# A change to a kernel

A Trainium2 kernel in Tile. Each change is traced through the code before it is run; then its result is given, and at the end why.

## The inputs

From the reference program:

~~~python
kernel_name = 'mk_gnn_resnorm_d1_gnn_r8_d3ed68'
~~~

The reference program's inputs, by name, type and shape:

~~~text
x: float32 [12500, 256]
src: int32 [212500]
dst: int32 [212500]
L0_gnn_W_gc: float32 [256, 256]
L0_gnn_b_gc: float32 [256]
L0_gnn_W_res: float32 [256, 256]
L0_gnn_b_res: float32 [256]
L0_gnn_Wg: float32 [256, 64]
L0_gnn_bg: float32 [64]
L0_gnn_w1: float32 [64, 256, 512]
L0_gnn_b1: float32 [64, 512]
L0_gnn_w2: float32 [64, 512, 256]
L0_gnn_b2: float32 [64, 256]
L0_gnn_gamma: float32 [256]
L0_gnn_beta: float32 [256]
~~~

## The kernel

This version passes the check below. Parts that the changes do not touch are left out, as marked.

~~~python
import heapq
from contextlib import ExitStack
import concourse.bass as bass
import concourse.tile as tile
from concourse import mybir
from concourse._compat import with_exitstack
F32 = mybir.dt.float32
F16 = mybir.dt.float16
BF16 = mybir.dt.bfloat16
I32 = mybir.dt.int32
U32 = mybir.dt.uint32
AF = mybir.ActivationFunctionType
ALU = mybir.AluOpType
AX = mybir.AxisListType
PSUM = bass.MemoryType.PSUM
DRAM = bass.MemoryType.DRAM
P = 128
N = 12500
D = 256
H = 512
E = 64
# ... lines 22 to 24 left out
NT = (N + P - 1) // P
NP = NT * P
RAG = N - (NT - 1) * P
# ... lines 28 to 32 left out
GR = 12
HG = 14
HC = HG * GR
HE = HC * P
# ... lines 37 to 39 left out
UG = HG + NL
MC = UG * GR
# ... lines 42 to 47 left out
NC = MC + SC
# ... lines 49 to 56 left out
NPW = 2 * NP // PW
# ... lines 58 to 60 left out
NOWHERE = 2 * NP
# ... lines 62 to 64 left out
H_STEP = (GR * P * N << 5) // M
L_STEP = (L * N << 5) // M
S_STEP = (SE * N << 5) // M
L_FROM = [(HE + b * BE) * N // M for b in range(NB)]
S_FROM = [(HE + b * BE + BL * L) * N // M for b in range(NB - 1)]
# ... lines 70 to 74 left out
        return L_FROM[b] + ((L_STEP * i) >> 5)
    b, i = divmod(g - UG, SB)
    return S_FROM[b] + ((S_STEP * i) >> 5)
def first_node(g):
    return min(max(center(g) - SL, 0), N - W)
def last_node(g):
    return min(center(g) + SL, N - W)
TD = max((last_node(g + 1) + W - 1) // P - first_node(g) // P + 1 for g in range(0, NG, 2))
TU = 16
TOKENS = [
    64, 62, 56, 45, 45, 44, 42, 41, 40, 40, 38, 38, 38, 37, 37, 36,
    35, 34, 33, 32, 31, 30, 30, 29, 28, 27, 26, 26, 25, 25, 24, 24,
# ... lines 87 to 93 stand in the diff
OUTSIDE = 1000000.0
GROUPS = [(t, 7) for t in range(0, 91, 7)] + [(91, 6)]
D2 = D + 2
LOADS = [(t, 8) for t in range(0, 96, 8)] + [(96, 1), (97, 1)]
DL = D + E
@with_exitstack
def gnn_moe_kernel(
    ctx: ExitStack,
    tc: tile.TileContext,
    x: bass.AP,
    src: bass.AP,
    dst: bass.AP,
    w_gc: bass.AP,
    w_res: bass.AP,
    b_gc: bass.AP,
    b_res: bass.AP,
    wg: bass.AP,
    bg: bass.AP,
    wpack: bass.AP,
    b2: bass.AP,
    gamma: bass.AP,
    beta: bass.AP,
    out: bass.AP,
):
    nc = tc.nc
    V, S, T, GP = nc.vector, nc.scalar, nc.tensor, nc.gpsimd
    DVE, SP = mybir.EngineType.DVE, mybir.EngineType.SP
    dram = ctx.enter_context(tc.tile_pool(name="dram", bufs=1, space=DRAM))
    const = ctx.enter_context(tc.tile_pool(name="const", bufs=1))
    h_d = dram.tile([N, D], F32, name="h_d")
    x2_d = dram.tile([N, D2], F32, name="x2_d")
    acc_d = dram.tile([1 + NPW, P, PW], F32, name="acc_d")
    early_d = dram.tile([NC2, P, 2, D], F32, name="early_d")
    z_d = dram.tile([NP + 4 * 2 * P, D], F32, name="z_d")
    def rows(t):
        return P if t < NT - 1 else RAG
    def whole(ap):
        return ap[: (NT - 1) * P].rearrange("(t p) d -> p t d", p=P)
    def part_of(ap, t0, n):
        if t0 < NT - 1:
            return whole(ap)[:, t0 : t0 + n]
        return ap[t0 * P : N].rearrange("(t p) d -> p t d", t=1)
    diff = const.tile([P, P], I32)
    GP.iota(diff, pattern=[[1, P]], base=0, channel_multiplier=-1)
    ident = const.tile([P, P], F32)
    V.tensor_scalar(ident, diff, 0.0, None, op0=ALU.is_equal)
    before = const.tile([P, P], BF16)
    V.tensor_scalar(before, diff, 0.0, None, op0=ALU.is_gt)
    below = const.tile([P, E], F32)
    V.tensor_scalar(below, diff[:, :E], 0.0, None, op0=ALU.is_lt)
# ... lines 144 to 147 left out
    lane_b = const.tile([P, P], BF16)
    GP.iota(
        lane_b, pattern=[[1, P]], base=0, channel_multiplier=0,
# ... lines 151 to 154 left out
    slots = const.tile([P, NSLOT], F16)
    GP.iota(
        slots, pattern=[[1, NSLOT]], base=0, channel_multiplier=0,
# ... lines 158 to 165 left out
    V.scalar_tensor_tensor(steps, ident, 0.5, steps, op0=ALU.mult, op1=ALU.add)
# ... lines 167 to 170 left out
    r_in = const.tile([P, NT], F32)
    deg_in = const.tile([P, NT + TD], F32)
    V.memset(deg_in, 0.0)
    def rsqrt(pool, o, d, tag=""):
        shape = [d.shape[0], d.shape[1]]
# ... lines 176 to 193 left out
    route = ctx.enter_context(tc.tile_pool(name="route", bufs=1))
# ... lines 195 to 197 left out
    snd = route.tile([P, NSLOT], BF16)
    slot, sorted_ = tables[:, 0], tables[:, 1]
    accp = ctx.enter_context(tc.tile_pool(name="acc", bufs=1))
    acc = accp.tile([P, 2 * NP], F32)
# ... lines 202 to 204 left out
    edge = edge_stack.enter_context(tc.tile_pool(name="edge", bufs=1))
    wcat = edge.tile([P, 4, DL], F32)
    bias = edge.tile([P, DL], F32)
    src_col = edge.tile([P, NC], I32)
    rel = edge.tile([P, NC], F32)
# ... lines 210 to 222 left out
    line = line_stack.enter_context(tc.tile_pool(name="line", bufs=1))
# ... lines 224 to 227 left out
    def early_row(c):
# ... lines 229 to 239 left out
        if c % 2:
            early["wait"].append((c, t))
    def stored():
        c, t = early["wait"].pop(0)
# ... lines 244 to 252 left out
    with ExitStack() as stack:
        one = stack.enter_context(tc.tile_pool(name="e_one", bufs=1))
        two = stack.enter_context(tc.tile_pool(name="e_two", bufs=2))
        ps1 = stack.enter_context(tc.tile_pool(name="e_ps1", bufs=1, space=PSUM))
        ps2 = stack.enter_context(tc.tile_pool(name="e_ps2", bufs=2, space=PSUM))
        hot_stack = stack.enter_context(ExitStack())
        sp = hot_stack.enter_context(tc.tile_pool(name="d_one", bufs=1))
        hp = hot_stack.enter_context(tc.tile_pool(name="d_hot", bufs=2))
# ... lines 261 to 298 left out
        last = HC - P
# ... lines 300 to 308 left out
        def columns(g):
# ... lines 310 to 527 left out
        T.matmul(deg, steps, s_sb, start=False, stop=True)
# ... lines 529 to 599 left out
    def squeeze(bit, a, n, q):
        by = 1 << bit
        lo = max(a, by)
# ... lines 603 to 614 left out
    with ExitStack() as stack:
        two = stack.enter_context(tc.tile_pool(name="h_two", bufs=2))
        ps2 = stack.enter_context(tc.tile_pool(name="h_ps2", bufs=2, space=PSUM))
# ... lines 618 to 621 left out
        held = []
# ... lines 623 to 637 left out
        for i, (t0, n) in enumerate(pieces):
            r = rows(t0)
            xt = xs[:r, t0 : t0 + n]
# ... lines 641 to 657 left out
        V.tensor_reduce(bad_s, bad, axis=AX.X, op=ALU.add)
# ... lines 659 to 669 left out
        with tc.If(unfit > 0):
            V.memset(acc, 0.0)
            def everywhere(e, n):
# ... lines 673 to 683 left out
                GP.indirect_dma_start(
# ... lines 685 to 687 left out
                    in_offset=bass.IndirectOffsetOnAxis(ap=s_c[:, :1], axis=0),
                )
                with tc.For_i(0, NT, 1) as t:
                    o_c = two.tile([P, P], F32, name="o_c")
                    V.tensor_scalar(o_c, lane, d_c, None, op0=ALU.is_equal)
                    V.tensor_scalar_add(d_c, d_c, float(-P))
                    p_c = ps2.tile([P, 4, P], F32, name="p_c")
                    for h in range(2):
                        T.matmul(
                            p_c[:, h], r_c[:, h * P : (h + 1) * P], o_c, start=True, stop=True
                        )
                    T.matmul(p_c[:, 2, 0:1], o_c, ones_f[:, 0:1], start=True, stop=True)
                    m = acc2[:, :, bass.ds(t * P, P)]
                    V.tensor_add(m, p_c[:, 0:2], m)
                    m = deg_in[:, bass.ds(t, 1)]
# ... lines 703 to 706 left out
            V.memset(rel[:, :HC], -1.0)
            V.memset(rel[:, MC:], -1.0)
            V.memset(fits[:, 0:1], 0.0)
            V.memset(fits[:, 1:2], -1.0)
            nc.sync.dma_start(
                acc_d[1:].rearrange("a p f -> p a f"), acc.rearrange("p (a f) -> p a f", f=PW)
            )
    line_stack.close()
    with ExitStack() as stack:
        ps3 = stack.enter_context(tc.tile_pool(name="s_ps3", bufs=2, space=PSUM))
        ps2 = stack.enter_context(tc.tile_pool(name="s_ps2", bufs=2, space=PSUM))
        ps1 = stack.enter_context(tc.tile_pool(name="s_ps1", bufs=1, space=PSUM))
        inner = stack.enter_context(ExitStack())
        one = inner.enter_context(tc.tile_pool(name="s_one", bufs=1))
        hp = inner.enter_context(tc.tile_pool(name="s_hot", bufs=5))
        two = inner.enter_context(tc.tile_pool(name="s_two", bufs=2))
        RR = 4
        ring = []
        for i in range(5):
            r = one.tile([P, RR, D2], F32, name=f"ring{i}")
            V.memset(r[:, :, D : D + 1], 1.0)
            V.memset(r[:, :, D + 1 :], 0.0)
            ring.append(r)
        again_ = []
        for i in range(2):
            r = one.tile([P, 2, D2], F32, name=f"again{i}")
            V.memset(r[:, :, D : D + 1], 1.0)
            V.memset(r[:, :, D + 1 :], 0.0)
            again_.append(r)
        factor = one.tile([P, SC], F32)
        spare = tables.rearrange("p a b c -> p (a b c)").bitcast(F32)
# ... lines 738 to 745 stand in the diff
            return min(LAG, max(1, (MC - 10 - t) // 12))
        def later(t, f, k=1):
            lag = lag_at(t)
            heapq.heappush(todo, (t + k * lag, len(given_at), f))
            given_at.append(t)
        given_at = []
        queue = {"gp": [], "pp": []}
        def take(name, t, f):
            queue[name].append(f)
            if len(queue[name]) == 1:
                later(t, f)
        def give(name, t):
            queue[name].pop(0)
            if queue[name]:
                later(t, queue[name][0])
# ... lines 761 to 766 left out
        laid_to = [HC]
        OR = 4
        turning, to_turn = [0], []
        def hold(t, f):
            to_turn.append(f)
            next_turn(t)
        def next_turn(t):
            while to_turn and turning[0] < 2:
                turning[0] += 1
                to_turn.pop(0)(t)
        def free_turn(t):
            turning[0] -= 1
            next_turn(t)
        o_of, o_last, row_last = {}, {}, {}
        p_of, s_of = {}, {}
        def one_hot(c):
            assert c < laid_to[0]
            u, j = divmod(c, OR)
            if j == 0:
                o_of[u] = hp.tile([P, OR, W], F32, name="o")
            o_last[u] = V.tensor_scalar(
                o_of[u][:, j], lane, rel[:, c : c + 1], None, op0=ALU.is_equal
            )
        def row(c):
# ... lines 791 to 793 left out
            i = GP.indirect_dma_start(
# ... lines 795 to 797 left out
                in_offset=bass.IndirectOffsetOnAxis(ap=src_col[:, c : c + 1], axis=0),
# ... lines 799 to 852 left out
        def numbers(g, s, t):
# ... lines 854 to 860 left out
            for i in range(2):
                V.tensor_scalar(
                    shift[:, i], lane, low[:, g - 1 + i : g + i], None, op0=ALU.is_equal
# ... lines 864 to 867 left out
            V.tensor_tensor(
                e, til[:, :, g - 1 : g + 1].rearrange("p i g -> p g i"),
                num.to_broadcast([P, 2, TD]), op=ALU.mult,
            )
            later(t, lambda t: hold(t, lambda t: turn(g, s, (shift, e), t)))
        def turn(g, s, deg, t):
            q = ps2.tile([P, 4 * P], F32, name="q")
            for h in range(2):
                T.transpose(q[:, h * P : (h + 1) * P], s[:, g % 2, h * P : (h + 1) * P], ident)
            if deg:
                shift, e = deg
                for i in range(2):
                    T.matmul(
                        q[:, 2 * P : 2 * P + TD], shift[:, i], e[:, i], start=i == 0, stop=i == 1
                    )
            later(t, lambda t: to_nodes(g, q, t))
        begins = {}
        begun = [0]
        added = {"main": 0, "again": UG}
        started = [-100]
        def to_nodes(g, q, t):
            which = "main" if g < UG else "again"
            if g % 4 == 0 or which not in begins:
                n = min(4 - g % 4, (UG if g < UG else NG) - g)
                _, r = nc.values_load_multi_w_load_instructions(
# ... lines 893 to 895 left out
                    max_val=N - W,
                    skip_runtime_bounds_check_because="n0_row is clamped where it is made",
                )
                begins[which] = g, r
            n0 = nc.s_assert_within(
                begins[which][1][g - begins[which][0]], first_node(g), last_node(g),
                skip_runtime_bounds_check_because="n0_row is clamped where it is made",
            )
            m = acc2[:, :, bass.ds(n0, W)]
            V.tensor_add(m, q[:, : 2 * P].rearrange("p (h n) -> p h n", h=2), m)
            if g % 2 == 0:
                free_turn(t)
                return
            k = first_node(g - 1) // P
            V.tensor_add(deg_in[:, k : k + TD], q[:, 2 * P : 2 * P + TD], deg_in[:, k : k + TD])
            free_turn(t)
            added[which] = g + 1
            ready = NT
            if added["main"] < UG:
                ready = first_node(added["main"]) // P
# ... lines 916 to 950 stand in the diff
            def scales(t):
                a = v["rsq_r"][:, :n]
                V.reciprocal(a, a)
                b = of("rsq_q", [P, 2])[:, :n]
                V.tensor_mul(b, a, a)
# ... lines 956 to 979 stand in the diff
                of("i8", [P, 2, 8], U32)
# ... lines 981 to 1054 stand in the diff
                    junk = of("junk", [P, E])
                    for k in range(2):
                        V.scalar_tensor_tensor(
                            junk[:r], lane[:r, :E], v["ix"][:r, i, k : k + 1], ahead[:r],
                            op0=ALU.is_equal, op1=ALU.mult, accum_out=v["rk"][:r, i, k : k + 1],
                        )
                give("pp", t)
                codes(t)
# ... lines 1063 to 1088 stand in the diff
                )
                lo = v["lo"][:r, i, k : k + 1]
                vals = two.tile([P, 2, P], BF16, name="vals", bufs=4)
                V.tensor_scalar(
                    vals[:r, 0], lane_b[:r], lo, float(P * (1 + t0 + i + k * NT)),
                    op0=ALU.is_equal, op1=ALU.mult,
                )
                V.tensor_scalar(
                    vals[:r, 1], lane_b[:r], lo, part[:r], op0=ALU.is_equal, op1=ALU.mult
# ... lines 1098 to 1110 stand in the diff
        def squeeze_all():
            steps_of = []
            for i in range(1, BITS):
                for a in range(0, L, 4 * P):
                    n = min(4 * P, L - a)
                    steps_of += squeeze(i, a, n, scratch[:NL, :n])
            for a in range(0, GR * P, 4 * P):
                v = slice(a, a + 4 * P)
                for k, to in enumerate(l_out):
                    q = scratch[:NL]
                    steps_of += [
                        lambda v=v, q=q, k=k: V.tensor_scalar(
                            q, l_w[:, v], 9, (1 << 14) - 1,
                            op0=ALU.arith_shift_right, op1=ALU.bitwise_and,
# ... lines 1125 to 1127 left out
                        lambda v=v, q=q, to=to: S.copy(to[:, v], q),
                    ]
            return steps_of
        def lay(j, which, t):
            squeezed[0] = True
            v = l_out[which]
            q = ps2.tile([P, 4 * P], F32, name="q").rearrange("p (a b) -> p a b", b=P)
            for i in range(4):
                T.transpose(
                    q[:, i, :NL], v[:, (j + i) * P : (j + i + 1) * P], ident[:NL, :NL]
                )
            at_row(t + 4, lambda t: laid(j, which, q, t))
        def laid(j, which, q, t):
            to = by_group((src_col, rel)[which][:, HC:MC])[:, :, j : j + 4].rearrange("p g a -> p a g")
            if which == 0:
                S.activation(to, q[:, :, :NL], AF.Copy, scale=fits[:, 0:1])
                free_turn(t)
            else:
                S.activation(
                    to, q[:, :, :NL], AF.Identity, scale=fits[:, 0:1], bias=fits[:, 1:2]
                )
                free_turn(t)
                if j == GR - 4:
                    for i in range(0, NL * GR, 4 * P):
                        at_row(t + 4 + i // P, lambda t, i=i: marks(i))
        def marks(i):
            c = HC + i
            n = min(4 * P, MC - c)
            laid_to[0] = c + n
            V.tensor_single_scalar(
                mark[:, i : i + n], rel[:, c : c + n], MARK - 0.5, op=ALU.is_gt
            )
            V.scalar_tensor_tensor(
                rel[:, c : c + n], mark[:, i : i + n], float(-MARK), rel[:, c : c + n],
                op0=ALU.mult, op1=ALU.add,
            )
        def at_row(c, f):
            heapq.heappush(todo, (c, len(given_at), f))
            given_at.append(c)
# ... lines 1167 to 1213 left out
        def look_up(k, wide, t):
# ... lines 1215 to 1220 left out
            at_row(t + 2, lambda t: factors(k, wide, p_r, t))
        def factors(k, wide, p_r, t):
            for i in range(2):
                c = 2 * k + i
                V.scalar_tensor_tensor(
                    wide[:, i * P : i * P + NT], lane[:, :NT], high[:, c : c + 1], p_r[:, i],
                    op0=ALU.is_equal, op1=ALU.mult, accum_out=factor[:, c : c + 1],
                )
            free_turn(t)
            for i in range(2):
                c = 2 * k + i
                V.tensor_scalar(
                    wide[:, i * P : (i + 1) * P], lane, rel[:, MC + c : MC + c + 1], None,
                    op0=ALU.is_equal,
                )
            at_row(t + 2, lambda t: scaled(k, wide, t))
        def scaled(k, wide, t):
            r = again_[k % 2]
            for i in range(2):
                c = 2 * k + i
                S.activation(r[:, i, :D], r[:, i, :D], AF.Copy, scale=factor[:, c : c + 1])
            at_row(t + 2, lambda t: sum_again(k, 0, wide, t))
        def sum_again(k, i, wide, t):
            g, j = divmod(2 * k + i, SR)
            T.matmul(
                p_again, wide[:, i * P : (i + 1) * P], again_[k % 2][:, i],
                start=j == 0, stop=j == SR - 1,
            )
            if j == SR - 1:
                at_row(t + 2, lambda t: out_of(UG + g, t))
            if i == 1 and k + 2 < NC2:
                at_row(max(t + 1, fetch_at[k + 2]), lambda t: fetch_again(k + 2, t))
            if i == 0:
                if j == SR - 1:
                    at_row(t + 4, lambda t: sum_again(k, 1, wide, t))
# ... lines 1256 to 1259 left out
        }):
            AHEAD = 12
            fetch(0)
            cleared([0, NPW // 2])
            for i in range(1, NPW // 2):
                at_row(20 + 20 * i, lambda t, i=i: cleared(
                    [j for j in (i, NPW // 2 + i) if j < NPW - 4]
                ))
            at_row(40, lambda t: nc.sync.dma_start(z_d[N:NP], acc_d[0][: NP - N, :D]))
            for i in range(2):
                at_row(50 + 10 * i, lambda t, i=i: nc.sync.dma_start(
                    z_d[NP + i * 4 * P : NP + (i + 1) * 4 * P].rearrange(
                        "(p r) d -> p (r d)", r=4
# ... lines 1273 to 1278 stand in the diff
            for c in range(MC):
                row(c)
                if c + AHEAD < MC:
                    one_hot(c + AHEAD)
                while todo and todo[0][0] <= c:
                    heapq.heappop(todo)[2](c)
            while todo:
# ... lines 1286 to 1304 stand in the diff
    over_n = route.tile([1, 1], I32)
    with ExitStack() as stack:
        one = stack.enter_context(tc.tile_pool(name="b_one", bufs=1))
        ps1 = stack.enter_context(tc.tile_pool(name="b_ps1", bufs=1, space=PSUM))
        junk = one.tile([E, E], F32)
        cnt = one.tile([E, 1], F32)
        V.scalar_tensor_tensor(
            junk, total[:E], 1.0, ident[:E, :E], op0=ALU.mult, op1=ALU.mult, accum_out=cnt
        )
        pos = one.tile([E, 2], F32)
        V.tensor_scalar(
            junk, total[:E], cnt, None, op0=ALU.is_gt, op1=ALU.add, accum_out=pos[:, 0:1]
        )
        V.scalar_tensor_tensor(
            junk, total[:E], cnt, below[:E], op0=ALU.is_equal, op1=ALU.mult,
# ... lines 1320 to 1322 left out
        perm = one.tile([E, E], F32)
        V.tensor_scalar(perm, lane[:E, :E], pos[:, 0:1], None, op0=ALU.is_equal)
        V.tensor_copy(pos[:, 0:1], part[:E])
        V.tensor_scalar_min(pos[:, 1:2], cnt, float(CAP))
        ord_p = ps1.tile([1, 2, E], F32)
        for k in range(2):
            T.matmul(ord_p[:, k], pos[:, k : k + 1], perm, start=True, stop=True)
        V.tensor_copy(exp_row, ord_p[:, 0])
        V.tensor_scalar_mul(exp8_row, ord_p[:, 0], float(RPE))
        V.tensor_copy(total[0:1], ord_p[:, 1])
    with ExitStack() as stack:
        wp = stack.enter_context(tc.tile_pool(name="w", bufs=3))
        one = stack.enter_context(tc.tile_pool(name="x_one", bufs=1))
        two = stack.enter_context(tc.tile_pool(name="x_two", bufs=2))
        ps1 = stack.enter_context(tc.tile_pool(name="x_ps1", bufs=1, space=PSUM))
        ps2 = stack.enter_context(tc.tile_pool(name="x_ps2", bufs=2, space=PSUM))
        REGS = 4
        def load(e):
            w = wp.tile([P, WROW], F32, name="w")
            nc.sync.dma_start(w, wpack[bass.ds(e, 1)].rearrange("a p f -> p (a f)"))
            bb = wp.tile([P, D], F32, name="bb")
            nc.sync.dma_start(bb, b2[bass.ds(e, 1)].to_broadcast([P, D]))
            return w, bb
        def overfull():
            room = one.tile([1, E], F32)
            at = 0
            for b in sorted(set(TOKENS), reverse=True):
                V.memset(room[:, at : at + TOKENS.count(b)], float(b * TU))
                at += TOKENS.count(b)
            V.tensor_tensor(room, total[0:1], room, op=ALU.is_gt)
            some = one.tile([1, 1], F32)
            V.tensor_reduce(some, room, axis=AX.X, op=ALU.add)
            V.tensor_copy(over_n, some)
        def gather(at, m):
            xg = []
            for k in range(0, m, P):
                r = min(P, m - k)
                k //= P
                g = two.tile([P, D2], F32, name="xg", bufs=16)
                GP.indirect_dma_start(
                    out=g[:r],
                    out_offset=None,
                    in_=x2_d,
                    in_offset=bass.IndirectOffsetOnAxis(ap=at[:r, 0, k : k + 1], axis=0),
                )
                xg.append(g[:r])
            return xg
        def turn(xg):
            xtp = ps1.tile([P, 2, 4 * P], F32, name="xtp")
            for k, g in enumerate(xg):
                r = g.shape[0]
                for c in range(2):
                    T.transpose(
                        xtp[:, c, k * P : k * P + r], g[:, c * P : (c + 1) * P], ident[:r, :r]
                    )
            m = k * P + r
            xT = two.tile([P, 2, 4 * P], F32, name="xT")
            V.tensor_copy(xT[:, :, :m], xtp[:, :, :m])
            return xT
        def hidden(w, xT, m):
            w1 = w[:, : 2 * H].rearrange("p (c h) -> p c h", h=H)
            h1 = two.tile([P, 4, 4 * P], F32, name="h1")
            for j in range(4):
                hp = ps2.tile([P, 4 * P], F32, name="hp", bufs=4)
                for c in range(2):
                    T.matmul(
                        hp[:, :m], w1[:, c, j * P : (j + 1) * P], xT[:, c, :m],
                        start=c == 0, stop=c == 1,
                    )
                S.activation(
                    h1[:, j, :m], hp[:, :m], AF.Gelu,
                    bias=w[:, 2 * H + 4 * D + j : 2 * H + 4 * D + j + 1],
                )
            return h1
        def gates_of(xg, second):
            gate = two.tile([P, 4], F32, name="gate", bufs=4)
            for k, g in enumerate(xg):
                r = g.shape[0]
                V.scalar_tensor_tensor(
                    gate[:r, k : k + 1], second[:r, k : k + 1], g[:, D + 1 :], g[:, D : D + 1],
                    op0=ALU.mult, op1=ALU.add,
                )
# ... lines 1405 to 1427 stand in the diff
                st = GP.indirect_dma_start(
                    out=z_d,
                    out_offset=bass.IndirectOffsetOnAxis(
                        ap=at[:r, 1, k : k + 1], axis=0
                    ),
                    in_=yo[:r],
                    in_offset=None,
                    compute_op=ALU.add,
                )
# ... lines 1437 to 1456 stand in the diff
            for j in range(k):
                m = (n - b + k - j - 1) // (k - j)
                parts.append((i, b, min(m * P, TOKENS[i] * TU - b * P)))
                b += m
        AHEAD = 3
        xg, given = {}, {}
# ... lines 1463 to 1478 stand in the diff
                        skip_runtime_bounds_check_because="exp8_row is an order of the experts",
# ... lines 1480 to 1495 stand in the diff
        def turned(q):
            i, b, m = parts[q]
            gate[q] = gates_of(xg[q], snd_sorted[:, i * RPE + b : i * RPE + b + 4])
            return turn(xg.pop(q))
        gate = {}
        snd_sorted = one.tile([P, NSLOT], F32)
# ... lines 1502 to 1507 stand in the diff
                    t0, n = LOADS[(q - 6) // 4]
                    r = rows(t0)
                    nc.sync.dma_start(xs[:r, t0 : t0 + n], part_of(x, t0, n))
                h1 = hidden(given[i][0], xT, m)
                if q + AHEAD < len(parts):
                    begin(q + AHEAD)
                if q + 1 < len(parts):
                    xT = turned(q + 1)
                outputs(*given[i], table(q), gate.pop(q), h1, m, f"expert{i}")
                if q == 16:
                    overfull()
        with tc.If(nc.values_load(over_n[0:1, 0:1]) > 0):
            for a in range(NT):
                r = rows(a)
                again = two.tile([P, D], F32, name="yo", bufs=6)
                nc.sync.dma_start(again[:r], x2_d[a * P : a * P + r, :D])
                nc.sync.dma_start(z_d[a * P : a * P + r], again[:r])
            with tc.For_i(0, E, 1) as e:
                w, bb = load(e)
                at = two.tile([P, 2, RPE], I32, name="at")
                V.tensor_copy(at, slot[:, :, bass.ds(e * RPE, RPE)])
                second = two.tile([P, RPE], F32, name="second")
                V.tensor_copy(second, snd[:, bass.ds(e * RPE, RPE)])
                for b in range(0, RPE, 4):
                    ab = at[:, :, b : b + 4]
                    g = gather(ab, 4 * P)
                    gb = gates_of(g, second[:, b : b + 4])
                    outputs(w, bb, ab, gb, hidden(w, turn(g), 4 * P), 4 * P, None)
    with ExitStack() as stack:
        one = stack.enter_context(tc.tile_pool(name="f_one", bufs=1))
        two = stack.enter_context(tc.tile_pool(name="f_two", bufs=2))
        zq = stack.enter_context(tc.tile_pool(name="f_z", bufs=1))
        ps1 = stack.enter_context(tc.tile_pool(name="f_ps1", bufs=1, space=PSUM))
        ps2 = stack.enter_context(tc.tile_pool(name="f_ps2", bufs=5, space=PSUM))
# ... lines 1542 to 1546 left out
        z3 = z_d[:NP].rearrange("(t p) d -> p t d", p=P)
# ... lines 1548 to 1552 left out
        S.activation(stat[:, 0, 0, 0:1], ones_f[:, 0:1], AF.Sqrt)
        def feature(t, h, n=1):
            u, i = divmod(t, 8)
            if t == NT - 1:
                u, i = u + 1, 0
            return homes[u][:, i : i + n, h * P : (h + 1) * P]
        for t0, n in [(0, 4), (4, 4)] + LOADS[1:]:
            r = rows(t0)
            u, i = (t0 // 8, t0 % 8) if t0 < NT - 1 else (len(homes) - 1, 0)
# ... lines 1562 to 1564 left out
            for b in range(0, n, 4) if t0 < NT - 2 else [-1]:
                for h in range(2):
                    q = ps2.tile([P, 4, P], F32, name="q")
                    at = 0
# ... lines 1569 to 1602 left out
        base = one.tile([P, 2], F32)
# ... lines 1604 to 1610 left out
        for g, units in enumerate(sets):
# ... lines 1612 to 1614 left out
            at = 0
            for u in units:
# ... lines 1617 to 1625 left out
                for i in range(0, n, 2):
                    k = min(2, n - i)
                    q = ps2.tile([P, 4, P], F32, name="q")
                    for j in range(k):
                        t = t0 + i + j
                        for h in range(2):
                            to, y = q[:r, 2 * j + h], feature(t, h)[:, 0, :r]
# ... lines 1633 to 1658 left out
            at = 0
            for u in units:
# ... lines 1661 to 1663 left out
                for i in range(n):
                    S.activation(
                        z[:, i], z[:, i], AF.Identity,
                        bias=m[:r, at : at + 1], scale=rs[:r, at : at + 1],
# ... lines 1668 to 1672 left out
def kernel(**inputs):
# ... lines 1674 to 1678 left out
    w2 = a["w2"].reshape(E, 4, P, D).transpose(0, 2, 1, 3).reshape(E, P, 4 * D)
    b1 = a["b1"].reshape(E, 4, P).transpose(0, 2, 1)
    given = {
# ... lines 1682 to 1708 left out
~~~

## The check

Each version is built for the chip and then run in the instruction-level simulator with its race detector on. The run must end, and the outputs must be finite and agree with the reference within bounds. A version can fail by a data race, a semaphore race, a deadlock, NaN or inf, wrong values, a read of memory that it has not written, or a refusal by the build. The simulator fills memory that was never written with NaN and refuses most reads of bytes that still belong to an earlier tile. Tile gives a tile its slot at its first write; tiles of one tag take their slots in the order in which the code first writes them, while other ready work may be reordered; a deadlock over slots is found when the kernel is built. The race detector takes semaphore waits and drains, with what follows from them, as order. Queue order serves between TensorE's matmuls and transposes, except in the row-tile case below; on another engine it does not order a compute instruction's write after an earlier compute instruction's read, whatever the distance. It also counts as data races, when nothing orders them, two engines on one PSUM bank and 32-partition quadrant, reads included; two matmuls from different row tiles of one tiling mode into one bank and quadrant; and two Pool instructions in which different Q7 cores both read or both write the same 16 partitions, the cores being counted from each operand's start partition. A wait on an engine's compute instruction covers its earlier compute instructions. Most reads of SBUF or PSUM bytes last written under another tensor's name are refused, padding included.

## Change 1, to the kernel above

~~~diff
--- before.py
+++ after.py
@@ -87,7 +87,6 @@
     24, 24, 23, 22, 22, 22, 21, 21, 21, 21, 20, 20, 19, 19, 19, 18,
     18, 18, 17, 16, 16, 16, 15, 15, 14, 14, 13, 13, 13, 13, 12, 11,
 ]
-TURN = 96
 RPE = CAP // P
 NSLOT = E * RPE
 WROW = 2 * H + 4 * D + 4
@@ -738,8 +737,19 @@
         tab = ps1.tile([P, NSLOT], F32, name="tab")
         banks = [ps1.tile([P, 4 * P], F32, name=f"bank{i}") for i in range(2)]
         gps = [b[:, :DL] for b in banks]
-        p_again = ps1.tile([P, D2], F32, name="p_again")
+        banks.append(ps1.tile([P, 4 * P], F32, name="bank2"))
+        p_again = banks[2][:, :D2]
+        gps.append(banks[2][:, :DL])
         pps = [b[:, DL : DL + 2 * E].rearrange("p (k e) -> p k e", e=E) for b in banks]
+        END = NT - 3
+        y_end = rel[:, HC : HC + 3 * DL].rearrange("p (i c) -> p i c", i=3)
+        spots = {"at": HC}
+        def spot(n, dt=F32):
+            a = spots["at"]
+            k = n // 2 if dt == BF16 else n
+            spots["at"] = a + k
+            v = src_col[:, a : a + k]
+            return v if dt == I32 else v.bitcast(dt)
         LAG = 11
         todo = []
         def lag_at(t):
@@ -916,35 +926,48 @@
             if added["again"] < NG:
                 ready = min(ready, first_node(added["again"]) // P)
             while begun[0] < NT:
-                n = 2 if begun[0] < NT - 2 else 1
+                n = 1 if begun[0] == 0 else 2 if begun[0] < END else 3
                 if begun[0] + n > ready:
                     break
                 at = max(t, started[0] + max(6, 2 * lag_at(t) + 2))
                 started[0] = at
-                if at > t:
+                if n < 3 and at > t:
                     at_row(at, lambda t, t0=begun[0], n=n: nodes(t0, n, t))
                 else:
                     nodes(begun[0], n, t)
                 begun[0] += n
         xts = {}
         def fetch(t0):
-            if t0 >= NT:
+            if t0 >= END:
                 return
-            n, r = (2, P) if t0 < NT - 2 else (1, rows(t0))
+            n = 2 if t0 else 1
             xts[t0] = two.tile([P, 2, D], F32, name="xt", bufs=3)
-            S.dma_start(xts[t0][:r, :n], x[t0 * P : t0 * P + (n - 1) * P + r].rearrange(
-                "(t p) d -> p t d", p=r))
+            S.dma_start(xts[t0][:, :n], x[t0 * P : (t0 + n) * P].rearrange("(t p) d -> p t d", p=P))
         def nodes(t0, n, t):
-            r = rows(t0)
-            fetch(t0 + n)
-            xt = xts.pop(t0)
+            last = n == 3
+            at_row(t + 12, lambda t: fetch(t0 + n))
             v = {}
-            d_in = two.tile([P, 2], F32, name="d_in")
-            d_in = d_in[:, :n]
+            def of(name, shape, dt=F32, bufs=None):
+                if last and shape[1] == 2:
+                    m = 1
+                    for k in shape[2:]:
+                        m *= k
+                    o = spot(3 * m, dt)
+                    if len(shape) == 3:
+                        o = o.rearrange("p (a b) -> p a b", a=3)
+                else:
+                    o = two.tile(shape, dt, name=name, bufs=bufs)
+                v[name] = o
+                return o
+            d_in = of("d_in", [P, 2])[:, :n]
             V.tensor_scalar_max(d_in, deg_in[:, t0 : t0 + n], 1.0)
-            def of(name, shape, dt=F32, bufs=None):
-                v[name] = two.tile(shape, dt, name=name, bufs=bufs)
-                return v[name]
+            def by_rows(to, of):
+                k = n if not last else 2
+                nc.sync.dma_start(
+                    to[t0 * P : (t0 + k) * P].rearrange("(t p) d -> p t d", p=P), of[:, :k]
+                )
+                if last:
+                    nc.sync.dma_start(to[(t0 + k) * P : N], of[:RAG, k])
             def square_root(t):
                 S.activation(of("rsq_r", [P, 2])[:, :n], d_in, AF.Sqrt)
                 later(t, scales)
@@ -956,24 +979,25 @@
                 V.tensor_mul(b, b, d_in)
                 V.tensor_scalar(b, b, -0.5, 1.5, op0=ALU.mult, op1=ALU.add)
                 V.tensor_mul(r_in[:, t0 : t0 + n], a, b)
+                if last:
+                    both_done(t)
+                    return
                 V.tensor_mul(of("root", [P, 2])[:, :n], d_in, r_in[:, t0 : t0 + n])
                 later(t, scale)
             def scale(t):
                 for i in range(n):
-                    S.activation(xt[:r, i], xt[:r, i], AF.Copy, scale=v["root"][:r, i : i + 1])
+                    S.activation(xt[:, i], xt[:, i], AF.Copy, scale=v["root"][:, i : i + 1])
                 later(t, lambda t: hold(t, turn_x))
             def turn_x(t):
                 v["q"] = ps2.tile([P, 4 * P], F32, name="q")
                 q = v["q"].rearrange("p (i k n) -> p i k n", i=2, k=2)
                 for i in range(n):
                     for k in range(2):
-                        T.transpose(
-                            q[:, i, k, :r], xt[:r, i, k * P : (k + 1) * P], ident[:r, :r]
-                        )
+                        T.transpose(q[:, i, k], xt[:, i, k * P : (k + 1) * P], ident)
                 later(t, turned)
             def turned(t):
                 q = v.pop("q").rearrange("p (i k n) -> p i k n", i=2, k=2)
-                S.copy(of("xT", [P, 2, 2, P])[:, :n, :, :r], q[:, :n, :, :r])
+                S.copy(of("xT", [P, 2, 2, P])[:, :n], q[:, :n])
                 free_turn(t)
                 of("y", [P, 2, DL])
                 of("top", [P, 2, 8])
@@ -981,74 +1005,80 @@
                 take("gp", t, dense)
             def dense(t):
                 for i in range(n):
-                    a = (t0 + i) * P
+                    a, r = (t0 + i) * P, rows(t0 + i)
                     for k in range(2):
                         T.matmul(
                             gps[i][:r], acc2[:, k, a : a + r], wcat[:, k],
-                            start=k == 0, stop=False,
+                            start=k == 0, stop=last and k == 1,
                         )
-                    for k in range(2):
+                    for k in range(0 if last else 2):
                         T.matmul(
                             gps[i][:r], v["xT"][:, i, k, :r], wcat[:, 2 + k],
                             start=False, stop=k == 1,
                         )
-                later(t, best)
+                if last:
+                    both_done(t)
+                else:
+                    later(t, best)
+            def both_done(t):
+                v["done"] = v.get("done", 0) + 1
+                if v["done"] == 2:
+                    later(t, best)
             def best(t):
                 y, top, i8 = v["y"], v["top"], v["i8"]
                 for i in range(n):
+                    r = rows(t0 + i)
                     V.scalar_tensor_tensor(
-                        y[:r, i], gps[i][:r], r_in[:r, t0 + i : t0 + i + 1], bias[:r],
-                        op0=ALU.mult, op1=ALU.add,
+                        y[:r, i], gps[i][:r], r_in[:r, t0 + i : t0 + i + 1],
+                        y[:r, i] if last else bias[:r], op0=ALU.mult, op1=ALU.add,
                     )
                 give("gp", t)
                 for i in range(n):
+                    r = rows(t0 + i)
                     V.max(top[:r, i], y[:r, i, D:])
                 for i in range(n):
+                    r = rows(t0 + i)
                     V.max_index(i8[:r, i], top[:r, i], y[:r, i, D:])
-                nc.sync.dma_start(
-                    z_d[t0 * P : t0 * P + (n - 1) * P + r].rearrange("(t p) d -> p t d", p=r),
-                    y[:r, :n, :D],
-                )
-                V.tensor_sub(of("less", [P, 2])[:r, :n], top[:r, :n, 1], top[:r, :n, 0])
+                by_rows(z_d, y[:, :, :D])
+                V.tensor_sub(of("less", [P, 2])[:, :n], top[:, :n, 1], top[:, :n, 0])
                 later(t, exponential)
                 ix = of("ix", [P, 2, 2])
-                V.tensor_copy(ix[:r, :n], i8[:r, :n, 0:2])
+                V.tensor_copy(ix[:, :n], i8[:, :n, 0:2])
                 o1 = of("o1", [P, 2, E], BF16)
                 both = of("both", [P, 2, E], BF16)
                 for j in range(n):
                     V.tensor_scalar(
-                        o1[:r, j], lane_b[:r, :E], ix[:r, j, 0:1], None, op0=ALU.is_equal
+                        o1[:, j], lane_b[:, :E], ix[:, j, 0:1], None, op0=ALU.is_equal
                     )
                     V.scalar_tensor_tensor(
-                        both[:r, j], lane_b[:r, :E], ix[:r, j, 1:2], o1[:r, j],
+                        both[:, j], lane_b[:, :E], ix[:, j, 1:2], o1[:, j],
                         op0=ALU.is_equal, op1=ALU.add,
                     )
                 of("rk", [P, 2, 2])
                 take("pp", t, count)
             def exponential(t):
-                S.activation(v["less"][:r, :n], v["less"][:r, :n], AF.Exp)
+                S.activation(v["less"][:, :n], v["less"][:, :n], AF.Exp)
                 later(t, gates)
             def gates(t):
-                e, y = v["less"][:r, :n], v["y"]
-                p = of("gate", [P, 2])[:r, :n]
+                e, y = v["less"][:, :n], v["y"]
+                p = of("gate", [P, 2])[:, :n]
                 V.tensor_scalar_add(p, e, 1.0)
                 V.reciprocal(p, p)
-                V.tensor_copy(y[:r, :n, D], p)
+                V.tensor_copy(y[:, :n, D], p)
                 V.scalar_tensor_tensor(
-                    y[:r, :n, D + 1], e, -1.0, p, op0=ALU.add, op1=ALU.mult
-                )
-                nc.sync.dma_start(
-                    x2_d[t0 * P : t0 * P + (n - 1) * P + r].rearrange("(t p) d -> p t d", p=r),
-                    y[:r, :n, :D2],
-                )
+                    y[:, :n, D + 1], e, -1.0, p, op0=ALU.add, op1=ALU.mult
+                )
+                by_rows(x2_d, y[:, :, :D2])
             def count(t):
                 both = v["both"]
                 for i in range(n):
+                    r = rows(t0 + i)
                     T.matmul(pps[i][:r, 0], before[:r, :r], both[:r, i], start=True, stop=True)
                     T.matmul(pps[i][:, 1], ones_b[:r], both[:r, i], start=True, stop=True)
                 later(t, ranks)
             def ranks(t):
                 for i in range(n):
+                    r = rows(t0 + i)
                     ahead = of("ahead", [P, E])
                     V.tensor_add(ahead[:r], pps[i][:r, 0], total[:r])
                     V.tensor_add(total, pps[i][:, 1], total)
@@ -1063,26 +1093,27 @@
             def codes(t):
                 rk, ix = v["rk"], v["ix"]
                 rk_i = of("rk_i", [P, 2, 2], I32)
-                V.tensor_copy(rk_i[:r, :n], rk[:r, :n])
-                V.tensor_single_scalar(rk_i[:r, :n], rk_i[:r, :n], 7, op=ALU.arith_shift_right)
+                V.tensor_copy(rk_i[:, :n], rk[:, :n])
+                V.tensor_single_scalar(rk_i[:, :n], rk_i[:, :n], 7, op=ALU.arith_shift_right)
                 blk = of("blk", [P, 2, 2])
-                V.tensor_copy(blk[:r, :n], rk_i[:r, :n])
+                V.tensor_copy(blk[:, :n], rk_i[:, :n])
                 V.scalar_tensor_tensor(
-                    of("lo", [P, 2, 2])[:r, :n], blk[:r, :n], float(-P), rk[:r, :n],
+                    of("lo", [P, 2, 2])[:, :n], blk[:, :n], float(-P), rk[:, :n],
                     op0=ALU.mult, op1=ALU.add,
                 )
                 code = of("code", [P, 2, 2])
                 V.tensor_scalar(
-                    code[:r, :n], blk[:r, :n], float(RPE), OUTSIDE, op0=ALU.is_ge, op1=ALU.mult
-                )
-                V.tensor_add(code[:r, :n], code[:r, :n], blk[:r, :n])
+                    code[:, :n], blk[:, :n], float(RPE), OUTSIDE, op0=ALU.is_ge, op1=ALU.mult
+                )
+                V.tensor_add(code[:, :n], code[:, :n], blk[:, :n])
                 V.scalar_tensor_tensor(
-                    code[:r, :n], ix[:r, :n], float(RPE), code[:r, :n], op0=ALU.mult, op1=ALU.add
+                    code[:, :n], ix[:, :n], float(RPE), code[:, :n], op0=ALU.mult, op1=ALU.add
                 )
                 for i in range(n):
                     for k in range(2):
                         later(t, lambda t, i=i, k=k: entries(i, k, t), (2 * i + k) / 2)
             def entries(i, k, t):
+                r = rows(t0 + i)
                 at = two.tile([P, NSLOT], BF16, name="at", bufs=4)
                 V.tensor_scalar(
                     at[:r], slots[:r], v["code"][:r, i, k : k + 1], None, op0=ALU.is_equal
@@ -1098,13 +1129,50 @@
                 )
                 later(t, lambda t: enter(i, k, at, vals, t))
             def enter(i, k, at, vals, t):
+                r = rows(t0 + i)
+                entered[0] += 1
                 for m in range(2):
                     assert squeezed[0]
                     T.matmul(
                         tab, vals[:r, m], at[:r],
-                        start=t0 + i + k + m == 0, stop=t0 + i == NT - 1 and k + m == 2,
+                        start=entered[0] + m == 1, stop=entered[0] + m == 2 * NT + 1,
                     )
+            if last:
+                v["y"] = y_end
+                of("top", [P, 2, 8])
+                of("i8", [P, 2, 8], U32)
+                take("gp", t, dense)
+            else:
+                xt = xts.pop(t0)
             later(t, square_root)
+        entered = [0]
+        def x_part(i, t):
+            a, r = (END + i) * P, rows(END + i)
+            xt = two.tile([P, D], F32, name="x_end", bufs=1)
+            S.dma_start(xt[:r], x[a : a + r])
+            def turn_x(t):
+                q = ps2.tile([P, 4 * P], F32, name="q")
+                q = q[:, : 2 * P].rearrange("p (k n) -> p k n", k=2)
+                for k in range(2):
+                    T.transpose(q[:, k, :r], xt[:r, k * P : (k + 1) * P], ident[:r, :r])
+                later(t, lambda t: turned(q, t))
+            def turned(q, t):
+                xT = xt.rearrange("p (k n) -> p k n", k=2)
+                S.copy(xT[:, :, :r], q[:, :, :r])
+                free_turn(t)
+                take("gp", t, lambda t: product(xT, t))
+            def product(xT, t):
+                for k in range(2):
+                    T.matmul(
+                        gps[0][:r], xT[:, k, :r], wcat[:, 2 + k], start=k == 0, stop=k == 1
+                    )
+                later(t, base)
+            def base(t):
+                V.tensor_add(y_end[:r, i], gps[0][:r], bias[:r])
+                give("gp", t)
+                if i < 2:
+                    x_part(i + 1, t)
+            at_row(t + 8, lambda t: hold(t, turn_x))
         scratch = tab.bitcast(I32)
         l_out = [late[:NL, k * GR * P : (k + 1) * GR * P] for k in range(2)]
         squeezed = [False]
@@ -1273,6 +1341,7 @@
                     ),
                     acc_d[0][:, : 4 * D],
                 ))
+            at_row(MC - 240, lambda t: x_part(0, t))
             compact_by(HC - AHEAD)
             for c in range(AHEAD):
                 one_hot(c)
@@ -1286,19 +1355,13 @@
                 t, _, f = heapq.heappop(todo)
                 f(t)
         inner.close()
-        one = stack.enter_context(tc.tile_pool(name="s_end", bufs=1))
-        spread = one.tile([P, NSLOT], I32)
+        assert entered[0] == 2 * NT and len(xts) == 0
+        dead = acc[:, NP + 62 * P : NP + 74 * P].rearrange("p (k n) -> p k n", k=3)
+        node, free, spread = dead[:, 0], dead[:, 1], dead[:, 2].bitcast(I32)
         GP.iota(spread, pattern=[[0, E], [P, RPE]], base=N, channel_multiplier=1)
-        second = one.tile([P, NSLOT], F32)
-        V.tensor_single_scalar(second, tab, P * (NT + 1) - 0.5, op=ALU.is_gt)
-        node = one.tile([P, NSLOT], F32)
-        V.scalar_tensor_tensor(node, second, float(-NP), tab, op0=ALU.mult, op1=ALU.add)
+        V.tensor_single_scalar(snd, tab, P * (NT + 1) - 0.5, op=ALU.is_gt)
+        V.scalar_tensor_tensor(node, snd, float(-NP), tab, op0=ALU.mult, op1=ALU.add)
         V.tensor_scalar(slot[:, 0], node, float(-P), 0.0, op0=ALU.add, op1=ALU.max)
-        V.tensor_copy(snd, second)
-        free = one.tile([P, NSLOT], F32)
-        V.tensor_single_scalar(free, tab, 0.0, op=ALU.is_equal)
-        V.tensor_tensor(free, free, spread, op=ALU.mult)
-        V.tensor_tensor(slot[:, 1], free, slot[:, 0], op=ALU.add)
     edge_stack.close()
     exp_row = route.tile([1, E], I32)
     exp8_row = route.tile([1, E], I32)
@@ -1405,23 +1468,14 @@
             return gate
         def outputs(w, bb, at, gate, h1, m, group):
             w2 = w[:, 2 * H : 2 * H + 4 * D].rearrange("p (c d) -> p c d", d=D)
-            n = -(-m // P)
-            a = (n - 1) * P
-            turned_last = m - a <= TURN
-            if turned_last:
-                yt = turned_outputs(w2, h1[:, :, a:m], m - a)
-            for k in range(n):
+            for k in range(-(-m // P)):
                 r = min(P, m - k * P)
                 yp = ps2.tile([P, D], F32, name="yp")
-                if turned_last and k == n - 1:
-                    for c in range(2):
-                        T.transpose(yp[:r, c * P : (c + 1) * P], yt[:, c, :r], ident)
-                else:
-                    for j in range(4):
-                        T.matmul(
-                            yp[:r], h1[:, j, k * P : k * P + r], w2[:, j],
-                            start=j == 0, stop=j == 3,
-                        )
+                for j in range(4):
+                    T.matmul(
+                        yp[:r], h1[:, j, k * P : k * P + r], w2[:, j],
+                        start=j == 0, stop=j == 3,
+                    )
                 yo = two.tile([P, D], F32, name="yo", bufs=6)
                 V.tensor_add(yo[:r], yp[:r], bb[:r])
                 V.tensor_scalar_mul(yo[:r], yo[:r], gate[:r, k : k + 1])
@@ -1437,20 +1491,8 @@
                 if group:
                     tc.declare_no_dep(st.ins, group=group, reason="no node has an expert twice")
                     tc.add_to_no_dep_group(group, st.ins)
-        def turned_outputs(w2, h1, r):
-            ytp = ps2.tile([P, 4 * P], F32, name="hp", bufs=4)
-            ytp = ytp[:, : 2 * P].rearrange("p (c r) -> p c r", c=2)
-            for c in range(2):
-                for j in range(4):
-                    T.matmul(
-                        ytp[:, c, :r], w2[:, j, c * P : (c + 1) * P], h1[:, j],
-                        start=j == 0, stop=j == 3,
-                    )
-            yt = two.tile([P, 2, P], F32, name="yt")
-            S.copy(yt[:, :, :r], ytp[:, :, :r])
-            return yt
         parts = []
-        for i in range(E):
+        for i in [E - 1, *range(E - 1)]:
             n = -(-TOKENS[i] * TU // P)
             k = -(-n // 4)
             b = 0
@@ -1463,16 +1505,18 @@
         def begin(q):
             i, b, m = parts[q]
             if b == 0:
-                if i % REGS == 0:
+                k = 0 if i == E - 1 else i % REGS
+                if k == 0:
+                    n = 1 if i == E - 1 else min(REGS, E - 1 - i)
                     _, regs = nc.values_load_multi_w_load_instructions(
-                        exp_row[0:1, i : i + REGS],
+                        exp_row[0:1, i : i + n],
                         engines=[SP],
                         min_val=0,
                         max_val=E - 1,
                         skip_runtime_bounds_check_because="exp_row is an order of the experts",
                     )
                     _, columns = nc.values_load_multi_w_load_instructions(
-                        exp8_row[0:1, i : i + REGS],
+                        exp8_row[0:1, i : i + n],
                         engines=[DVE],
                         min_val=0,
                         max_val=(E - 1) * RPE,
@@ -1480,16 +1524,19 @@
                     )
                     given["regs"] = regs, columns
                 regs, columns = given["regs"]
-                V.tensor_copy(
-                    sorted_[:, :, i * RPE : (i + 1) * RPE],
-                    slot[:, :, bass.ds(columns[i % REGS], RPE)],
-                )
-                V.tensor_copy(
-                    snd_sorted[:, i * RPE : (i + 1) * RPE],
-                    snd[:, bass.ds(columns[i % REGS], RPE)],
-                )
-                given[i] = load(regs[i % REGS])
+                columns_of[i] = columns[k]
+                sort_slots(i, 0)
+                if q >= AHEAD:
+                    sort_slots(i, 1)
+                given[i] = load(regs[k])
             xg[q] = gather(table(q), m)
+        columns_of = {}
+        def sort_slots(i, which):
+            to = slice(i * RPE, (i + 1) * RPE)
+            of = bass.ds(columns_of[i], RPE)
+            V.tensor_copy(sorted_[:, which, to], slot[:, which, of])
+            if which:
+                V.tensor_copy(snd_sorted[:, to], snd[:, of])
         def table(q):
             i, b, m = parts[q]
             return sorted_[:, :, i * RPE + b : i * RPE + b + 4]
@@ -1502,6 +1549,10 @@
         with tc.manual_schedule(engines={mybir.EngineType.PE}):
             for q in range(AHEAD):
                 begin(q)
+            V.scalar_tensor_tensor(free, node, 0.0, spread, op0=ALU.is_equal, op1=ALU.mult)
+            V.tensor_tensor(slot[:, 1], free, slot[:, 0], op=ALU.add)
+            for i in sorted({parts[q][0] for q in range(AHEAD)}):
+                sort_slots(i, 1)
             xT = turned(0)
             for q, (i, b, m) in enumerate(parts):
                 if q >= 6 and q % 4 == 2 and (q - 6) // 4 < len(LOADS):
~~~

### Trace

1. Hunks in order.
- `TURN` removed.
- PSUM pool `s_ps1`: `p_again` becomes `bank2[:, :D2]`; `gps[2]`, `pps[2]` are views of `bank2`. `END = 95`; `y_end` aliases `rel[:, HC : HC + 960]`; `spot` hands out columns of `src_col` from `HC`.
- Node grouping: 1, then pairs, then one group of 3 at `END`.
- `fetch` moved 12 rows later; `of` uses `spot` for the last group; `by_rows` stores.
- `scales`, `dense`, `best`: `both_done` join; many `[:r]` slices dropped.
- `enter`: `start`/`stop` from the counter `entered`.
- New `x_part`: tag `x_end`, tag `q`, `gps[0]`, writes `y_end`.
- `at_row(MC - 240, ... x_part(0, t))`.
- Pool `s_end` removed; `node`, `free`, `spread` alias `acc`; `snd` written directly.
- `turned_outputs` removed; expert order `[63, 0..62]`; `sort_slots` split; `slot[:, 1]` computed after the first three `begin`.

2. Numbers. `NT = 98`, `NP = 12544`, `RAG = 12500 - 97*128 = 84`, `DL = 320`, `D2 = 258`, `HC = 168`. Groups: t0 = 0 (n=1), 1, 3, ..., 93 (n=2, tiles 93, 94), 95 (n=3, tiles 95, 96, 97). Entries: 2 + 47*4 + 6 = 196 = `2 * NT`, which meets the assert. `tab` as `[P, NSLOT]` fp32 matmul output and `dead` of 12*128/3 = 512 columns agree with `NSLOT = 512`, `RPE = 8`.

3. `fetch` timing. `fetch(0)` gives `xts[0]`. `nodes(0, 1, t)` pops it and schedules `fetch(1)` at t+12. The next group starts at `started + max(6, 2*lag+2)`, 24 rows at `LAG = 11`. Does a pop come before its fetch when the lag shrinks? `lag_at = min(11, max(1, (MC-10-t)//12))`: spacing 12 needs lag 5, so t at most MC-70; at spacing exactly 12 the fetch was pushed later than the `nodes` event and loses the tie on `len(given_at)` only if the `nodes` event was queued first. Whether a pair group still starts that late depends on `MC` and the group schedule, which are left out. A `KeyError` at build is possible, not shown.

4. `y_end` aliasing `rel`. `x_part(0)` starts at row MC-240; `base` writes `y_end[:r, 0]` = `rel[:, 168:488]`, later `rel[:, 488:808]` and `rel[:, 808:1128]`. `one_hot(c)` reads `rel[:, c]` up to 12 rows ahead, so at MC-240 all columns below MC-228 are consumed. Safe when MC-228 ≥ 1128 roughly, counting the later start of parts 1 and 2. With chunks of about 128 edges over `UG*12` columns, `NL` is left out, so `MC` cannot be formed. `spot` likewise overwrites `src_col` from column 168, about 6 KiB/4 at most: sizes below. `rel[:, MC + c]` used by `factors` lies beyond.

5. `spot` total for the last group: `d_in` 3, `top` 24, `i8` 24, `rsq_r` 3, `rsq_q` 3, `less` 3, `ix` 6, `o1` 96, `both` 96, `rk` 6, `gate` 3, `rk_i`, `blk`, `lo`, `code` 6 each: 291 columns, 168..459. These columns were gather indices for rows long since issued; Tile tracks the Pool DMA reads of `src_col` against the VectorE writes. `ahead` and `junk` have `shape[1] = 64` and stay pool tiles. `o1` begins at column 168+66, 4-byte aligned.

6. Dropped `[:r]` in the last group: who wrote rows 84..127 of tile 97? `best` writes `V.max(top[:r, i], ...)` and `V.max_index(i8[:r, i], ...)` with r = 84 for i = 2. Then `V.tensor_sub(less[:, :n], top[:, :n, 1], top[:, :n, 0])` reads all 128 partitions. Partitions 84..127 of `top[:, 2]` are `src_col` bytes, written under the same name as int32 node indices (through `laid`, columns ≥ `HC`). So the read is not refused. As fp32 those bit patterns (0..12499) are subnormals: finite, difference about 0, `Exp` gives 1, gate 0.5. `ix` from `i8` junk: uint32 values below 12500, finite. `rk[84:, 2]` is not written by `ranks` (`accum_out=v["rk"][:r, ...]`), subnormal, converts to 0. The aliasing closes this suspicion, provided `laid` wrote all partitions; it writes `to` over 128 partitions from `q[:, :, :NL]`.

7. Junk rows leaving. `by_rows` stores `of[:RAG, k]` for tile 97; `count`, `entries`, `enter` use `[:r]`. `gates` writes `y[:, :n, D]` on all partitions, only writes. `best` reads `y[:r, i]`, written by `base` with the same r. No junk row reaches DRAM.

8. Arithmetic of the last group. Normal path: y = r_in*(acc·Wa + (x*root)·Wb) + bias with root = d_in*r_in, so r_in*root ≈ 1. Last path: y_end = x·Wb + bias, then y = r_in*(acc·Wa) + y_end. Equal. In `x_part`, `xT` overwrites `xt` in place from `q`; for r = 84 `S.copy(xT[:, :, :r])` writes 128 partitions, columns 0..83 and 128..211, and `product` reads exactly `xT[:, k, :r]`. `x_end` with `bufs=1`: part i+1 is allocated in `base`, after `product` of part i.

9. `bank2` shared. `gps[2]` is first written by the last `dense`, which needs `ready = 98`, so `added["again"] == NG`; every `out_of` read of `p_again` is traced before. `start=True` on k = 0 clears the bank bits. `count` writes `pps[2]` after `best`, each matmul with `start=True, stop=True`. Same tile, so Tile serialises engines on the bank. Bank count is unchanged, since `p_again` was padded to a bank.

10. Join. `take("gp", t, dense)` and `square_root` → `scales` each call `both_done`; `best` runs at the second. Does `best` follow `base` for i = 2? Three parts of about 8 + 4 lags of 11 rows each, roughly 160 rows from MC-240, end near MC-80, ahead of the last group, which waits for the final edges.

11. `enter`: first call `entered = 1`, m = 0 → start; call 196, m = 1 → 197 = `2*NT+1` → stop. Consistent.

12. `dead` = `acc[:, NP+7936 : NP+9472]`, inside the second half, nodes 7936..9471, read by `dense` of tiles 62..73 earlier. `acc` outlives `edge_stack`. `snd` bf16 holds 0/1 exactly; `node = tab - NP*snd`. Here codes are `P*(1+t+k*NT)+part`, and `P*NT = NP`. `free` now tests `node == 0` instead of `tab == 0`: filled slots give node ≥ 128, empty give 0; equivalent. `spread` int32 view as in1 was already an int32 operand, converted on read, below 2^24.

13. Expert loop. q = 0: i = 63, 176 tokens, one part, registers n = 1. q = 1, 2: expert 0, 1024 tokens, two parts; registers for 0..3. `gather` reads `at[:r, 0, ...]` only, written by `sort_slots(i, 0)`. `slot[:, 1]` is then written and `sort_slots(63, 1)`, `sort_slots(0, 1)` fill `sorted_[:, 1]` and `snd_sorted` before `turned(0)`. i = 60 loads n = 3, k up to 2. `w` has three slots with experts 63, 0, 1 live at q = 0, released in PE order. Holding column registers a little longer is a small build risk.

14. Weighing. No fault is certain from the printed lines. Open risks: the `fetch` order of step 3, the size of `MC` in step 4, `xs` possibly aliasing `acc` in omitted lines. The riskiest new access is the full-partition read of `top`/`i8`/`rk` for tile 97, closed by `v = src_col[:, a : a + k]` and `of[:RAG, k]`. The forecast is a pass.

Verdict before the run: it passes the check (chance of passing: 62 in 100).

### Result

The version deadlocked.

~~~text
DeadlockException: Deadlock detected!
Tile xT_19597 (needed by I-19598, InstTensorCopy from kernel.py::1000) is waiting for a slot of tag 'xT' (without tag= or offset=, a tile's tag is its name) of pool 's_two' (bufs=2); all of that tag's slots are held by xT_19191, xT_19399.
Tile at_19698 (needed by I-19699, InstTensorScalarPtr from kernel.py::1118) is waiting for a slot of tag 'at' (without tag= or offset=, a tile's tag is its name) of pool 's_two' (bufs=4); all of that tag's slots are held by at_19534, at_19580, at_19609, at_19665.
If the tiles on a line above must be live at the same time, raise bufs= for their tag or give some of them another tag.
  line 1756, in kernel: with tile.TileContext(nc) as tc:
~~~

## Trying a fix

Line 1000 is `S.copy(of("xT", ...))`: it wants a third `xT` while xT_19191 and xT_19399 still await their `dense`. Each user of queue "gp" holds it for two lags, 22 rows at `LAG = 11`, and groups start every `2 * lag + 2 = 24` rows, leaving 2 rows spare. `x_part` puts three more users into that queue, 22 rows each. A tile is read 11 rows after its copy plus the backlog; two slots allow 48 rows, so a backlog beyond 37 fails, and two parts bring about 40. The `at_19698` line is likely a consequence: the matmuls in `enter` stand behind PE work that needs the blocked copy. One repair is to keep the parts from delaying groups. When `dense` begins, `gps[0]` is idle, so a waiting product and its `base` can run there without a third 2 KiB slot.

~~~diff
--- before.py
+++ after.py
@@ -1005,4 +1005,6 @@
                 take("gp", t, dense)
             def dense(t):
+                while x_ready:
+                    x_ready.pop(0)(t)
                 for i in range(n):
                     a, r = (t0 + i) * P, rows(t0 + i)
@@ -1147,4 +1149,5 @@
             later(t, square_root)
         entered = [0]
+        x_ready = []
         def x_part(i, t):
             a, r = (END + i) * P, rows(END + i)
@@ -1161,5 +1164,8 @@
                 S.copy(xT[:, :, :r], q[:, :, :r])
                 free_turn(t)
-                take("gp", t, lambda t: product(xT, t))
+                if queue["gp"]:
+                    x_ready.append(lambda t: product(xT, t))
+                else:
+                    product(xT, t)
             def product(xT, t):
                 for k in range(2):
@@ -1167,8 +1173,7 @@
                         gps[0][:r], xT[:, k, :r], wcat[:, 2 + k], start=k == 0, stop=k == 1
                     )
-                later(t, base)
+                base(t)
             def base(t):
                 V.tensor_add(y_end[:r, i], gps[0][:r], bias[:r])
-                give("gp", t)
                 if i < 2:
                     x_part(i + 1, t)
~~~

Groups pass through "gp" without the extra 22-row holds, so an `xT` is read before the second next copy. The product is read by `base` before `dense` overwrites `gps[0]`, and no memory is added. Parts may now finish somewhat earlier, so `y_end` must still lie on consumed columns of `rel`, and the third part must precede the last group's `best`. A fault in the last group's aliases may have been hidden, which lowers the odds. Chance of passing: 71 in 100.

The patched version passed the check.

The run confirms that keeping the parts out of queue "gp" removes the deadlock; it was not run on a chip. It tests neither the backlog of about 40 rows nor the link to the `at` line, which rests on left-out scheduling lines. The 24 rows between groups are a minimum: `ready` can space them wider, and the lines that set that pace are left out, so the row counts are an estimate. The patch cures the fault. It gives up the trace-time lag between `product` and `base`; Tile still orders the read after the matmuls. The final `assert` could also check that `x_ready` is empty.

## Why change 1 failed

The deciding rule comes from the message: a third tile of a tag with `bufs=2` must have a freed slot, so the reads that free one must not stand behind work that waits for the new tile.

In the passing kernel the spacing protected `xT`. A group's two-lag hold of the token ended before the next group needed it, so `dense` followed `turned` by one lag. `turned` writes `xT` without waiting for the token, so any backlog there lengthens the tile's life. The step that closes the cycle on TensorE rests on left-out lines.

On a chip. The build stops while the instructions are being ordered, so no program exists and nothing reaches a chip.

The trace in hindsight. No step visited the `"gp"` queue as a shared resource. Step 1 listed `gps[0]` for `x_part`. Step 8 counted only "`x_end` with `bufs=1`". Step 10 timed the parts as "about 8 + 4 lags of 11 rows each, roughly 160 rows", and asked only whether they end in time, not whether they delay a group. The printed `take`, `give` and `s_two` with `bufs=2` were enough to ask it.

Step 10 also miscounts: a part has three lags, so 41 rows each at a lag of 11 and at most 123 in all without queueing. Step 3's bound holds: spacing falls to 12 at MC-81 and goes below 12 only after MC-70.

The places that step 14 lists as risks (`fetch` order, the size of `MC`, the aliases) are unchanged in the patched version, which passed.

To carry over. When a change adds a user to a trace-time token such as `take`/`give`, add its hold time to the existing holds and compare with the group spacing. Then recount the live tiles against `bufs` for each tag written before the token is granted and freed after it.
